# A change to a kernel

A Trainium2 kernel in raw Bass. Each change is traced through the code before it is run; then its result is given, and at the end why.

## The inputs

From the reference program:

~~~python
kernel_name = 'mk_decoder_postln_d1_seqx_r4_0bc2cd'
~~~

The reference program's inputs, by name, type and shape:

~~~text
x: float32 [32, 112, 256]
ctx_1024: float32 [32, 375, 256]
mask_BxS2_bf1: bool [32, 375]
L0_attn_W_in: float32 [256, 256]
L0_attn_Kx: float32 [128, 1, 3]
L0_attn_Kz: float32 [128, 1, 3]
L0_attn_W_xproj: float32 [32, 128]
L0_attn_W_dt: float32 [128, 16]
L0_attn_b_dt: float32 [128]
L0_attn_A_log: float32 [128, 8]
L0_attn_D: float32 [128]
L0_attn_W_out: float32 [256, 256]
L0_xattn_Wq: float32 [256, 1024]
L0_xattn_Wk: float32 [256, 1024]
L0_xattn_Wv: float32 [256, 1024]
L0_xattn_Wo: float32 [1024, 256]
L0_xattn_inv_temp: float32 [16]
L0_ffn_Wr: float32 [256, 8]
L0_ffn_br: float32 [8]
L0_ffn_W1: float32 [8, 256, 1024]
L0_ffn_b1: float32 [8, 1024]
L0_ffn_W2: float32 [8, 1024, 256]
L0_ffn_b2: float32 [8, 256]
~~~

## The kernel

This version passes the check below. Parts that the changes do not touch are left out, as marked.

~~~python
from contextlib import ExitStack
import concourse.bass as bass
from concourse import mybir
F32 = mybir.dt.float32
BF16 = mybir.dt.bfloat16
I32 = mybir.dt.int32
U8 = mybir.dt.uint8
ALU = mybir.AluOpType
ACT = mybir.ActivationFunctionType
AX_X = mybir.AxisListType.X
B, T, C = 32, 112, 256
S2 = 375
KC = C // 128
INNER, NSTATE, RANK, TAPS = 128, 8, 16, 3
GB = 4
GROUPS = B // GB
GT = GB * T
# ... lines 18 to 22 left out
PAIRS = H // 2
SC, NSC = 125, 3
TOPK = 32
E = 8
# ... lines 27 to 30 left out
NT = CAP // 128
HALF = CAP // 2
CX = C + 4
GATE1, GATE2, WHERE, TOKEN = C, C + 1, C + 2, C + 3
TB = -(-KC * NT // 4)
# ... lines 36 to 44 left out
def wait_apart(eng, met, *waits):
    waits = [(sem, value if isinstance(value, int) else eng.to_reg(value)) for sem, value in waits]
    eng.wait_ge(met, 1)
    for sem, value in waits:
        eng.wait_ge(sem, value)
def decoder_kernel(nc, out, ins):
    ctx = ExitStack()
    with ctx:
        def sb(name, shape, dt=F32):
            return ctx.enter_context(nc.sbuf_tensor(name, shape, dt))
        xres = sb("xres", [T, B + 1, CX])
        ident_sb = sb("ident_sb", [128, 128])
        logits = sb("logits", [T, B, E])
        fin = nc.dram_tensor("fin", [2 * N, C], F32).ap()
        xg = nc.dram_tensor("xg", [E * CAP, CX], F32).ap()
        routing = Routing(nc, ctx, xres, logits, xg)
        with ExitStack() as att_ctx:
# ... lines 62 to 64 left out
            attention_phase(nc, xres, logits, ident_sb, att, ins["ctxT"], routing, ins["lower"])
        expert_phase(nc, routing, ident_sb, ins["W1"], ins["b1T"], ins["W2"], ins["b2"], fin, xg)
        final_phase(nc, xres, fin, out)
class Routing:
    def __init__(self, nc, ctx, xres, logits, xg):
        def sb(name, shape, dt=F32):
            return ctx.enter_context(nc.sbuf_tensor("r_" + name, shape, dt))
        def sem(name):
            return ctx.enter_context(nc.semaphore("r_" + name))
        self.xres, self.logits, self.xg = xres, logits, xg
# ... lines 75 to 87 left out
        self.before = sb("before", [T, E, B])
# ... lines 89 to 116 left out
    def choose(self, dve, chunk):
# ... lines 118 to 124 left out
        lg, rest, tmp = self.logits[:, lo:hi, :], self.rest[:, lo:hi, :], self.tmp[:, lo:hi, :]
# ... lines 126 to 135 left out
        step(dve.scalar_tensor_tensor(rest, pick[0], GONE, lg, ALU.mult, ALU.add))
# ... lines 137 to 141 left out
        step(dve.tensor_tensor(self.sel[:, lo:hi, :], pick[0], pick[1], ALU.add))
# ... lines 143 to 159 left out
    def rank_chunk(self, dve, chunk, bank):
# ... lines 161 to 166 left out
        count, upto, before, rank = self.count[chunk], self.upto[chunk], self.before[:, :, lo:hi], self.rank[:, lo:hi, :]
# ... lines 168 to 170 left out
        step(dve.tensor_tensor_scan(upto[:].rearrange("p e b -> p (e b)"), self.reset[chunk][:].rearrange("p e b -> p (e b)"),
                                    count[:].rearrange("p e b -> p (e b)"), 0.0, ALU.mult, ALU.add))
        step(dve.tensor_tensor(before, upto[:], count[:], ALU.subtract))
        if chunk:
            size = CHUNKS[0][1] - CHUNKS[0][0]
            step(dve.tensor_tensor(before, before, self.upto[0][:, :, size - 1:size].to_broadcast([T, E, nb]), ALU.add))
        dve.tensor_tensor(rank, bank[0:T, 0:be].rearrange("p (b e) -> p b e", e=E), before.rearrange("p e b -> p b e"),
                          ALU.add).then_inc(self.count_read, 1)
        dve.wait_ge(self.count_read, chunk + 1)
        for c in range(2):
            step(dve.tensor_tensor(self.tmp[:, lo:hi, :], rank, self.pick[c][:, lo:hi, :], ALU.mult))
            step(dve.tensor_reduce(rankc[:, c, :], self.tmp[:, lo:hi, :], AX_X, ALU.add))
        step(dve.tensor_scalar(over, rankc, float(CAP), float(E * CAP), ALU.is_ge, ALU.mult))
        step(dve.tensor_scalar(slot_f, self.where[:, :, lo:hi], -float(CAP), float(E * CAP), ALU.mult, ALU.add))
        step(dve.tensor_tensor(slot_f, slot_f, rankc, ALU.add))
        step(dve.tensor_tensor(self.slot[:, :, lo:hi], slot_f, over, ALU.add))
        xres = self.xres
        dve.wait_ge(self.exp_done, chunk + 1)
        step(dve.tensor_scalar(self.den[:, lo:hi], self.gap[:, lo:hi], 1.0, None, ALU.add))
# ... lines 190 to 194 left out
    def send(self, pool, b, c):
        pool.indirect_dma_start(self.xg, bass.IndirectOffsetOnAxis(ap=self.slot[:, c, b:b + 1], axis=0), self.xres[:, b, :], None,
                                bounds_check=E * CAP - 1, oob_is_err=False).then_inc(self.sent, 16)
class AttentionInputs:
    LOADS = 16 * 9
    def __init__(self, nc, ctx):
        def sb(name, shape, dt=F32):
            return ctx.enter_context(nc.sbuf_tensor("x_" + name, shape, dt))
        self.wq = sb("wq", [128, KC, INNERX])
        self.wk = sb("wk", [128, KC, INNERX])
        self.wv = sb("wv", [128, KC, INNERX])
        self.wo = sb("wo", [128, PAIRS, C])
        self.wr = sb("wr", [128, KC, E])
# ... lines 208 to 211 left out
        self.ctx = [sb(f"ctx_sb{i}", [128, KC, S2]) for i in range(2)]
        self.loaded = ctx.enter_context(nc.semaphore("x_att_loaded"))
        self.ctx_loaded = [ctx.enter_context(nc.semaphore(f"x_ctx_loaded{i}")) for i in range(2)]
    def load(self, sp, ins):
# ... lines 216 to 223 left out
        sp.dma_start(self.wo[:], rows(ins["Wo"])).then_inc(self.loaded, 16)
        sp.dma_start(self.wr[:], rows(ins["Wr"])).then_inc(self.loaded, 16)
# ... lines 226 to 229 left out
def state_space_phase(nc, xres, ident_sb, att, ins, xT, x, W_inT, Kx, Kz, W_xprojT, W_dtT, b_dt, A_log, D, W_outT, rows_sel, ident, fin, xg):
    ctx = ExitStack()
    with ctx:
        def sb(name, shape, dt=F32):
            return ctx.enter_context(nc.sbuf_tensor("m_" + name, shape, dt))
        def ps(name, shape, dt=F32):
            return ctx.enter_context(nc.psum_tensor("m_" + name, shape, dt))
        def sem(name):
            return ctx.enter_context(nc.semaphore("m_" + name))
        w_in = sb("w_in", [128, KC, 2 * INNER])
# ... lines 240 to 242 left out
        w_out = sb("w_out", [INNER, 2, C])
# ... lines 244 to 253 left out
        xt = [sb(f"xt{i}", [128, KC, GT]) for i in range(2)]
# ... lines 255 to 266 left out
        summed = sb("summed", [T, GB, C])
# ... lines 268 to 274 left out
        o_ps = ps("o_ps", [T, 2, 512])
# ... lines 276 to 299 left out
        def is_first(k, below=1):
            return isinstance(k, int) and k < below
        block = ctx.enter_context(nc.Block())
        @block.sync
        def _(sp):
            def load(k, q):
                xt_src = xT.rearrange("(k p) n -> p k n", p=128)
                x_src = x.rearrange("b t c -> t b c")
                if isinstance(k, int):
                    sp.dma_start(xt[q][:], xt_src[:, :, k * GT:(k + 1) * GT]).then_inc(x_loaded[q], 16)
                    sp.dma_start(xres[:, k * GB:(k + 1) * GB, 0:C], x_src[:, k * GB:(k + 1) * GB, :]).then_inc(x_loaded[q], 16)
                else:
                    sp.dma_start(xt[q][:], xt_src[:, :, bass.ds(k * GT, GT)]).then_inc(x_loaded[q], 16)
                    sp.dma_start(xres[:, bass.ds(k * GB, GB), 0:C], x_src[:, bass.ds(k * GB, GB), :]).then_inc(x_loaded[q], 16)
# ... lines 314 to 331 left out
            for i in range(2 * N // (128 * BLANK_ROWS)):
                sp.dma_start(fin.rearrange("(i p r) c -> i p r c", p=128, r=BLANK_ROWS)[i], blank[:, :, 0:C]).then_inc(cleared, 16)
# ... lines 334 to 342 left out
        def _(pe):
            def h_product(k, half_k, q):
# ... lines 345 to 348 left out
                for half in range(2):
                    for c in range(KC):
                        mm = pe.matmul(h_ps[:, half, 0:GT], w_in[:, c, half * INNER:(half + 1) * INNER], xt[q][:, c, :],
                                       start=(c == 0), stop=(c == KC - 1))
                mm.then_inc(h_done, 1)
# ... lines 354 to 369 left out
            def out_product(k, q):
# ... lines 371 to 373 left out
                for b in range(GB):
                    at = slice((b % 2) * C, (b % 2 + 1) * C)
                    pe.matmul(o_ps[:, b // 2, at], y[:, b * T:(b + 1) * T], w_out[:, 0, :], start=True, stop=False)
                    mm = pe.matmul(o_ps[:, b // 2, at], xz[q][:, 1, b * T:(b + 1) * T], w_out[:, 1, :], start=False, stop=True)
                mm.then_inc(out_done, 1)
# ... lines 379 to 385 left out
            def step(a, nx):
# ... lines 387 to 404 left out
                for s in range(NSTATE):
# ... lines 406 to 408 left out
                    mm = pe.matmul(y_ps[:, 0:GT], ident_sb[:], drive[:, s, :], start=False, stop=(s == NSTATE - 1))
                mm.then_inc(ysum_done, 1)
# ... lines 411 to 414 left out
        def _(act):
            def pad_copy(k):
# ... lines 417 to 419 left out
                for half in range(2):
                    act.activation(pad[:, half, :, 1:T + 1], h_ps[:, half, 0:GT].rearrange("p (b t) -> p b t", b=GB),
                                   ACT.Copy).then_inc(pad_done, 1)
# ... lines 423 to 428 left out
            def low_rank(k):
# ... lines 430 to 433 left out
                act.activation(dt_sb[DT_AT:DT_AT + RANK, :], y_ps[DT_AT:DT_AT + RANK, 0:GT], ACT.Copy).then_inc(dt_done, 1)
# ... lines 435 to 446 left out
            def y_copy(k):
# ... lines 448 to 450 left out
                act.activation(y[:], y_ps[:, 0:GT], ACT.Copy).then_inc(y_done, 1)
# ... lines 452 to 512 left out
        def _(dve):
            def convolve(k):
                for tap in range(TAPS):
                    for half in range(2):
# ... lines 517 to 524 left out
                        else:
                            dve.wait_ge(taps_done, k * 4 + (tap - 1) * 2 + half + 1)
                            dve.scalar_tensor_tensor(dst, src, w, dst, ALU.mult, ALU.add).then_inc(
                                taps_done if tap == 1 else conv_done, 1)
            def delta(k, part):
                if part == 0:
# ... lines 531 to 533 left out
                    dve.tensor_scalar(dl[:, 0, :], h_ps[:, 0, 0:GT], bdt[:, 0:1], SOFTPLUS_CAP, ALU.add, ALU.min).then_inc(dcap_done, 1)
                if part == 1:
                    dve.wait_ge(exp_done, k + 1)
                    dve.tensor_scalar(dl[:, 3, :], dl[:, 1, :], 1.0, -1.0, ALU.add, ALU.add).then_inc(um_done, 1)
# ... lines 538 to 540 left out
                if part == 3:
                    dve.wait_ge(dfix_done, k + 1)
                    dve.wait_ge(log_done, k + 1)
                    dve.tensor_tensor(dl[:, 3, :], dl[:, 2, :], dl[:, 3, :], ALU.add).then_inc(dsum_done, 1)
# ... lines 545 to 547 left out
            def norm(k, part):
                if part == 0:
# ... lines 550 to 552 left out
                    for h in range(2):
                        if isinstance(k, int):
                            xr = xres[:, k * GB + 2 * h:k * GB + 2 * h + 2, 0:C]
                        else:
                            xr = xres[:, bass.ds(k * GB + 2 * h, 2), 0:C]
                        last = dve.tensor_tensor(summed[:, 2 * h:2 * h + 2, :], o_ps[:, h, :].rearrange("p (b c) -> p b c", b=2),
                                                 xr, ALU.add)
                    last.then_inc(res_done, 1)
                if part == 1:
                    dve.wait_ge(res_done, k + 1)
                    for b in range(GB):
                        last = dve.bn_stats(stats[:, b, :], summed[:, b, :])
# ... lines 565 to 570 left out
                if part == 3:
                    dve.wait_ge(mv_done, k + 1)
                    dve.tensor_scalar(veps[:], mv[:, :, 1], LN_EPS, None, ALU.add).then_inc(veps_done, 1)
                if part == 4:
                    dve.wait_ge(rstd_done, k + 1)
                    for b in range(GB):
                        if isinstance(k, int):
                            xr = xres[:, k * GB + b, 0:C]
                        else:
                            xr = xres[:, bass.ds(k * GB + b, 1), 0:C].rearrange("p b c -> p (b c)")
                        last = dve.tensor_scalar(xr, summed[:, b, :], mv[:, b, 0:1], rstd[:, b:b + 1], ALU.subtract, ALU.mult)
                    last.then_inc(norm_done, 1)
            def project(a):
# ... lines 584 to 599 left out
                dve.scalar_tensor_tensor(atmp[:, 1, :], alog[:], 0.0, atmp[:, 0, :], ALU.max, ALU.add).then_inc(set_done, 1)
                dve.wait_ge(set_done, 3)
                dve.tensor_scalar(aneg[:], atmp[:, 1, :], 1e-4, -1.0, ALU.add, ALU.mult).then_inc(ready, 1)
# ... lines 603 to 605 left out
            def step(a, nx):
# ... lines 607 to 631 left out
                dve.tensor_tensor_scan(drive[:].rearrange("p s t -> p (s t)"), decay[q][:].rearrange("p s t -> p (s t)"),
                                       drive[:].rearrange("p s t -> p (s t)"), 0.0, ALU.mult, ALU.add).then_inc(scan_done, 1)
# ... lines 634 to 654 left out
def attention_phase(nc, xres, logits, ident_sb, att, ctxT, routing, lower):
    ctx = ExitStack()
    with ctx:
        def sb(name, shape, dt=F32):
            return ctx.enter_context(nc.sbuf_tensor("x_" + name, shape, dt))
        def ps(name, shape, dt=F32):
            return ctx.enter_context(nc.psum_tensor("x_" + name, shape, dt))
        def sem(name):
            return ctx.enter_context(nc.semaphore("x_" + name))
        wq, wk, wv, wo, wr, br_sb, temp = att.wq, att.wk, att.wv, att.wo, att.wr, att.br, att.temp
# ... lines 665 to 667 left out
        xT = sb("xT_att", [128, KC, T])
        qT = sb("qT", [128, PAIRS, T])
        kT = sb("kT", [128, PAIRS, S2])
        v = sb("v", [SC, NSC, H, DH + 1])
        work = sb("work", [T, 2, S2])
        top = sb("top", [T, 2, 2, TOPK])
        s_sb = sb("s_sb", [T, 4, S2])
        prob = sb("prob", [T, 4, S2])
        nmax = sb("nmax", [T, 4])
        full_sum = sb("full_sum", [T, H])
        kept = sb("kept", [T, 2, S2])
        total = sb("total", [T, H])
        rtotal = sb("rtotal", [T, H])
        pT = sb("pT", [SC, 2, NSC, T])
        o = sb("o", [T, 8, DH])
        oT = sb("oT", [128, PAIRS, T])
        summed = sb("summed_att", [T, C])
        stats = sb("stats_att", [T, 6])
        mv = sb("mv_att", [T, 2])
        veps = sb("veps_att", [T, 1])
        rstd = sb("rstd_att", [T, 1])
        neghalf = sb("neghalf_att", [T, 1])
        x_stage = sb("x_stage", [T, C])
        x2 = sb("x2", [T, C])
        x2T = sb("x2T", [128, KC, T])
        s_ps = ps("s_ps", [T, 2, 512])
        pT_ps = ps("pT_ps", [SC, 2, 512])
        o_ps = ps("o_ps", [T, 2, 512])
        w_ps = ps("w_ps", [128, 2, 512])
        masked = sem("masked")
        wq_done = sem("wq_done")
        half_done = sem("att_half_done")
        xT_done, xT_copied = sem("xT_done"), sem("xT_copied")
        kq_done, kq_copied = sem("kq_done"), sem("kq_copied")
        v_done, v_copied = sem("v_done"), sem("v_copied")
        s_done, s_copied, max_done, rep_done = sem("s_done"), sem("s_copied"), sem("max_done"), sem("rep_done")
        nmax_done, exp_done, kept_done, p_done = sem("nmax_done"), sem("exp_done"), sem("kept_done"), sem("p_done")
        pT_done, pT_copied, pv_done = sem("pT_done"), sem("pT_copied"), sem("pv_done")
        total_done, rtotal_done, o_done = sem("total_done"), sem("rtotal_done"), sem("o_done")
        oT_done, oT_copied, wo_done = sem("oT_done"), sem("oT_copied"), sem("wo_done")
        sum_done, stats_done, mv_done = sem("sum_done"), sem("stats_done_att"), sem("mv_done_att")
        veps_done, rstd_done, x2_done = sem("veps_done_att"), sem("rstd_done_att"), sem("x2_done")
        x2T_done, x2T_copied = sem("x2T_done"), sem("x2T_copied")
# ... lines 711 to 716 stand in the diff
            with eng.Fori(0, (B - 1 - LAST) // 2) as i:
                batch((2 * i + 1, i, 1), (2 * i + 2, i + 1, 0), True, True)
                batch((2 * i + 2, i + 1, 0), (2 * i + 3, i + 1, 1), True, True)
            for n in range(B - LAST, B):
                batch((n, n // 2, n % 2), (n + 1, (n + 1) // 2, (n + 1) % 2), True, n < B - 1)
            lead_out((B - 1, B // 2 - 1, 1))
        def is_routed(b):
            return isinstance(b[0], int) and b[0] == B - LAST
        block = ctx.enter_context(nc.Block())
        @block.sync
        def _(sp):
            src = ctxT.rearrange("b (k p) s -> b p k s", p=128)
            sp.dma_start(routing.lower[:], lower).then_inc(routing.lower_loaded, 16)
            with sp.Fori(0, B // 2 - 1) as i:
                for p in range(2):
                    sp.wait_ge(loaded, LOADS)
                    sp.wait_ge(v_done, (2 * i + p) * PAIRS + PAIRS)
                    sp.dma_start(ctx_sb[p][:], src[bass.ds(2 * i + p + 2, 1)].rearrange("b p k s -> p (b k) s")).then_inc(
                        ctx_loaded[p], 16)
        @block.tensor
        def _(pe):
            def x_transpose(b):
                n, _, _ = b
                pe.wait_ge(stage_done, n + 1)
                for k in range(KC):
                    mm = pe.transpose(w_ps[:, 1, k * T:(k + 1) * T], x_stage[:, k * 128:(k + 1) * 128], ident_sb[0:T, 0:T])
                mm.then_inc(xT_done, 1)
            def keys_queries(b, p):
# ... lines 745 to 749 left out
                for k in range(KC):
                    pe.matmul(w_ps[:, 0, 0:S2], wk[:, k, p * 128:(p + 1) * 128], ctx_sb[par][:, k, :],
                              start=(k == 0), stop=(k == KC - 1))
                for k in range(KC):
                    mm = pe.matmul(w_ps[:, 0, 384:384 + T], wq[:, k, p * 128:(p + 1) * 128], xT[:, k, :],
                                   start=(k == 0), stop=(k == KC - 1))
                mm.then_inc(kq_done, 1)
            def values(b, p):
                n, half, par = b
                pe.wait_ge(v_copied, n * PAIRS + p)
                for c in range(NSC):
                    for k in range(KC):
                        mm = pe.matmul(w_ps[0:SC, 1, c * 128:(c + 1) * 128], ctx_sb[par][:, k, c * SC:(c + 1) * SC],
                                       wv[:, k, p * 128:(p + 1) * 128], start=(k == 0), stop=(k == KC - 1))
                mm.then_inc(v_done, 1)
            def scores(b, p):
                n, _, _ = b
                for hh in range(2):
# ... lines 768 to 770 left out
                    if not (isinstance(n, int) and n == 0 and h < 2):
                        pe.wait_ge(s_copied, n * H + (h - 1))
                    pe.matmul(s_ps[:, hh, 0:S2], pick[:, bass.ds(n, 1), :].rearrange("p b t -> p (b t)"), mask_bias[:],
# ... lines 774 to 777 left out
            def prob_transpose(b, p, hh):
# ... lines 779 to 781 left out
                if not (isinstance(n, int) and n == 0 and h < 2):
                    pe.wait_ge(pT_copied, n * H + (h - 1))
                for c in range(NSC):
                    mm = pe.transpose(pT_ps[:, hh, c * T:(c + 1) * T], prob[:, h % 4, c * SC:(c + 1) * SC], ident_sb[0:T, 0:T])
                mm.then_inc(pT_done, 1)
            def prob_values(b, p, hh):
# ... lines 788 to 790 left out
                if hh == 0:
                    pe.wait_ge(v_copied, n * PAIRS + p + 1)
                if h % 8 == 0:
                    pe.wait_ge(o_done, n * 2 + h // 8)
                for c in range(NSC):
                    at = slice(h % 4 * (DH + 1), (h % 4 + 1) * (DH + 1))
                    mm = pe.matmul(o_ps[:, h % 8 // 4, at], pT[:, hh, c, :], v[:, c, h, :],
                                   start=(c == 0), stop=(c == NSC - 1))
                if hh == 1:
                    mm.then_inc(pv_done, 1)
            def out_transpose(b, half):
                n, _, _ = b
                pe.wait_ge(o_done, n * 2 + half + 1)
                for q in range(4):
                    mm = pe.transpose(w_ps[:, 1, q * T:(q + 1) * T], o[:, 2 * q:2 * q + 2, :].rearrange("p h d -> p (h d)"),
                                      ident_sb[0:T, 0:T])
                mm.then_inc(oT_done, 1)
# ... lines 808 to 815 stand in the diff
                pe.wait_ge(x2_done, n + 1)
                for k in range(KC):
                    mm = pe.transpose(w_ps[:, 1, k * T:(k + 1) * T], x2[:, k * 128:(k + 1) * 128], ident_sb[0:T, 0:T])
                mm.then_inc(x2T_done, 1)
            def router(b):
# ... lines 821 to 827 stand in the diff
            def lead_in(b):
                pe.wait_ge(loaded, LOADS)
                x_transpose(b)
                pe.wait_ge(wq_done, 1)
                pe.wait_ge(masked, 2)
                for p in range(PAIRS):
                    keys_queries(b, p)
                    if p > 1:
                        values(b, p - 2)
                pe.wait_ge(v_copied, PAIRS - 2)
                x_transpose((1, 0, 1))
                scores(b, 0)
            def batch(b, nb, has_prev, has_next):
                for j in range(PAIRS):
                    prev, p = (b, j - 1) if j else (before(b), PAIRS - 1)
                    prev2, p2 = (b, j - 2) if j > 1 else (before(b), PAIRS - 2 + j)
                    if j > 1 or has_prev:
                        prob_values(prev2, p2, 1)
                    if j < PAIRS - 1:
                        scores(b, j + 1)
                    elif has_next:
                        scores(nb, 0)
                    if has_next:
                        keys_queries(nb, j)
                    if j or has_prev:
                        prob_transpose(prev, p, 0)
                    if j < 2:
                        if j == 0:
                            pe.wait_ge(xT_copied, b[0] + 2)
# ... lines 857 to 880 stand in the diff
                    if j == 4 and has_prev:
                        if has_next:
# ... lines 883 to 896 stand in the diff
                        x_transpose((nb[0] + 1, None, None))
            def lead_out(b):
                prob_values(b, PAIRS - 2, 1)
                prob_transpose(b, PAIRS - 1, 0)
                prob_transpose(b, PAIRS - 1, 1)
                prob_values(b, PAIRS - 1, 0)
                prob_values(b, PAIRS - 1, 1)
                pe.wait_ge(oT_copied, 2 * b[0] + 1)
                out_transpose(b, 1)
                out_project(b)
                x2_transpose(b)
                router(b)
            run(pe, batch, lead_in, lead_out)
        @block.scalar
        def _(act):
            def x_copy(n):
                act.wait_ge(xT_done, n + 1)
                act.wait_ge(kq_done, n * PAIRS)
                act.activation(xT[:].rearrange("p k t -> p (k t)"), w_ps[:, 1, 0:KC * T], ACT.Copy).then_inc(xT_copied, 1)
            def keys_queries(b, p):
                n, _, _ = b
                act.wait_ge(kq_done, n * PAIRS + p + 1)
                if not (isinstance(n, int) and n == 0):
                    act.wait_ge(s_done, (n - 1) * H + 2 * p + 2)
                act.activation(kT[:, p, :], w_ps[:, 0, 0:S2], ACT.Copy)
                act.activation(qT[:, p, :], w_ps[:, 0, 384:384 + T], ACT.Copy).then_inc(kq_copied, 1)
            def values(b, p):
                n, _, _ = b
                act.wait_ge(v_done, n * PAIRS + p + 1)
                if not (isinstance(n, int) and n == 0):
                    act.wait_ge(pv_done, (n - 1) * PAIRS + p + 1)
                act.activation(v[:, :, 2 * p:2 * p + 2, 0:DH],
                               w_ps[0:SC, 1, 0:NSC * 128].rearrange("p (c h d) -> p c h d", c=NSC, h=2),
                               ACT.Copy).then_inc(v_copied, 1)
            def prob_copy(b, p, hh):
# ... lines 932 to 934 left out
                if not (isinstance(n, int) and n == 0 and p == 0):
                    act.wait_ge(pv_done, n * PAIRS + p)
                act.activation(pT[:, hh, :, :].rearrange("p c t -> p (c t)"), pT_ps[:, hh, 0:NSC * T], ACT.Copy).then_inc(pT_copied, 1)
            def score_copy(b, p, hh):
# ... lines 939 to 941 left out
                if not (isinstance(n, int) and n == 0 and h < 4):
                    act.wait_ge(kept_done, n * H + (h - 3))
                act.activation(s_sb[:, h % 4, :], s_ps[:, hh, 0:S2], ACT.Copy).then_inc(s_copied, 1)
            def exps(b, p, hh):
                n, _, _ = b
                h = 2 * p + hh
                act.wait_ge(nmax_done, n * H + h + 1)
                if not (isinstance(n, int) and n == 0 and h < 4):
                    act.wait_ge(pT_done, n * H + (h - 3))
                act.activation(prob[:, h % 4, :], s_sb[:, h % 4, :], ACT.Exp, bias=nmax[:, h % 4:h % 4 + 1], scale=scale,
                               accum_out=full_sum[:, h:h + 1]).then_inc(exp_done, 1)
            def out_copy(b, half):
                n, _, _ = b
                act.wait_ge(oT_done, n * 2 + half + 1)
                if not (isinstance(n, int) and n == 0):
                    act.wait_ge(wo_done, n)
                act.activation(oT[:, 4 * half:4 * half + 4, :].rearrange("p q t -> p (q t)"), w_ps[:, 1, 0:4 * T],
                               ACT.Copy).then_inc(oT_copied, 1)
            def x2_copy(b):
                n, _, _ = b
                act.wait_ge(x2T_done, n + 1)
                act.activation(x2T[:].rearrange("p k t -> p (k t)"), w_ps[:, 1, 0:KC * T], ACT.Copy).then_inc(x2T_copied, 1)
            def before(b):
                return (b[0] - 1, None, None)
            def lead_in(b):
                x_copy(0)
                for p in range(PAIRS):
                    keys_queries(b, p)
                    if p > 1:
                        values(b, p - 2)
                x_copy(1)
                score_copy(b, 0, 0)
                score_copy(b, 0, 1)
            def batch(b, nb, has_prev, has_next):
                for j in range(PAIRS):
                    prev, p = (b, j - 1) if j else (before(b), PAIRS - 1)
                    exps(b, j, 0)
                    exps(b, j, 1)
                    if j < PAIRS - 1:
                        score_copy(b, j + 1, 0)
                    elif has_next:
                        score_copy(nb, 0, 0)
                    if has_next:
                        keys_queries(nb, j)
                    if j or has_prev:
                        prob_copy(prev, p, 0)
                    if j < PAIRS - 1:
                        score_copy(b, j + 1, 1)
                    elif has_next:
                        score_copy(nb, 0, 1)
                    if j < 2:
                        values(b, PAIRS - 2 + j)
                    elif has_next:
                        values(nb, j - 2)
                    if j or has_prev:
                        prob_copy(prev, p, 1)
                    if j == 2 and is_routed(b):
                        routing.exps(act, 0)
                    if j == 1 and has_prev:
                        out_copy(before(b), 1)
                    if j == 4 and has_prev:
                        x2_copy(before(b))
                    if j == 6:
                        out_copy(b, 0)
                    if j == PAIRS - 1 and has_next:
                        x_copy(nb[0] + 1)
            def lead_out(b):
                prob_copy(b, PAIRS - 1, 0)
                prob_copy(b, PAIRS - 1, 1)
                out_copy(b, 1)
                x2_copy(b)
            run(act, batch, lead_in, lead_out)
        @block.gpsimd
        def _(pool):
            pool.memset(neghalf[:], -0.5).then_inc(half_done, 1)
            pool.wait_ge(half_done, 1)
            def stage(n):
                pool.wait_ge(half_done, 1)
                pool.wait_ge(xT_done, n)
                pool.tensor_copy(x_stage[:], xres[:, bass.ds(n, 1), 0:C].rearrange("p b c -> p (b c)")).then_inc(stage_done, 1)
            def lead_in(b):
                stage(0)
                stage(1)
                routing.pool_tables(pool)
            def keep(n):
                pool.wait_ge(half_done, 1)
                pool.wait_ge(x2_done, n + 1)
                pool.tensor_copy(xres[:, bass.ds(n, 1), 0:C].rearrange("p b c -> p (b c)"), x2[:]).then_inc(x2_kept, 1)
# ... lines 1030 to 1032 left out
            def keep_mask(b, p, hh):
                n, _, _ = b
                waits = [(max_done, n * 64 + p * 8 + 6 + hh + 1)]
                if not (isinstance(n, int) and n == 0 and p == 0):
# ... lines 1037 to 1046 left out
            def max_negate(b, j, hh):
                n, _, _ = b
                h = 2 * j + hh
                if not (isinstance(n, int) and n == 0 and h < 4):
                    pool.wait_ge(exp_done, n * H + (h - 3))
                wait_apart(pool, half_done, (max_done, n * 64 + j * 8 + hh + 1))
                pool.tensor_scalar(nmax[:, h % 4:h % 4 + 1], top[:, j % 2, hh, 0:1], -scale, 0.0, ALU.mult, ALU.add).then_inc(
                    nmax_done, 1)
            def before(b):
                return (b[0] - 1, None, None)
            def batch(b, nb, has_prev, has_next):
                n = b[0]
                for j in range(PAIRS):
                    prev, p = (b, j - 1) if j else (before(b), PAIRS - 1)
                    if j or has_prev:
# ... lines 1062 to 1064 left out
                    if j or has_prev:
# ... lines 1066 to 1068 left out
                    if j == 3 and has_prev:
                        norm(n - 1)
                    if j == 5 and has_prev:
                        keep(n - 1)
                    if j == 5 and has_next:
                        stage(n + 2)
                    if isinstance(n, int) and n >= B - LAST:
# ... lines 1076 to 1090 left out
        def _(dve):
            def half_out(b, half, part):
# ... lines 1093 to 1095 left out
                o_half = o_ps[:, :, 0:4 * (DH + 1)].rearrange("p k (h d) -> p k h d", d=DH + 1)
                if part == 0:
                    dve.wait_ge(pv_done, n * PAIRS + 4 * half + 4)
                    dve.scalar_tensor_tensor(total[:, hs].rearrange("p (k h) -> p k h", k=2),
                                             full_sum[:, hs].rearrange("p (k h) -> p k h", k=2), 1e-8, o_half[:, :, :, DH],
                                             ALU.mult, ALU.add).then_inc(total_done, 1)
                if part == 1:
                    dve.wait_ge(total_done, m)
                    dve.reciprocal(rtotal[:, hs], total[:, hs]).then_inc(rtotal_done, 1)
                if part == 2:
                    dve.wait_ge(rtotal_done, m)
                    dve.wait_ge(oT_done, m - 1)
                    dve.tensor_tensor(o[:].rearrange("p (k h) d -> p k h d", k=2), o_half[:, :, :, 0:DH],
                                      rtotal[:, hs].rearrange("p (k h) -> p k h", k=2).unsqueeze(3).to_broadcast([T, 2, 4, DH]),
                                      ALU.mult).then_inc(o_done, 1)
            def residual(b, part):
                n, _, _ = b
# ... lines 1113 to 1119 stand in the diff
                if part == 2:
                    dve.wait_ge(wq_done, 1)
                    dve.wait_ge(stats_done, n + 1)
                    dve.bn_aggr(mv[:], stats[:]).then_inc(mv_done, 1)
                if part == 3:
                    dve.wait_ge(mv_done, n + 1)
                    dve.tensor_scalar(veps[:], mv[:, 1:2], LN_EPS, None, ALU.add).then_inc(veps_done, 1)
                if part == 4:
                    dve.wait_ge(rstd_done, n + 1)
                    dve.tensor_scalar(x2[:], summed[:], mv[:, 0:1], rstd[:, 0:1], ALU.subtract, ALU.mult).then_inc(x2_done, 1)
# ... lines 1130 to 1136 stand in the diff
            def lead_in(b):
                dve.memset(v[:, :, :, DH:DH + 1], 1.0)
                dve.memset(mask_bias[:], 0.0).then_inc(masked, 1)
                dve.wait_ge(masked, 1)
                dve.wait_ge(loaded, LOADS)
                dve.tensor_scalar(mask_bias[0:B, :], mask_u8[:], 1.0, 1e30, ALU.subtract, ALU.mult).then_inc(masked, 1)
                for k in range(KC):
                    w = wq[:, k, :].rearrange("p (h d) -> p h d", h=H)
                    last = dve.tensor_tensor(w, w, temp[:].unsqueeze(2).to_broadcast([128, H, DH]), ALU.mult)
                last.then_inc(wq_done, 1)
                routing.dve_tables(dve)
            def batch(b, nb, has_prev, has_next):
                n = b[0]
                for j in range(PAIRS):
                    if is_routed(b) and j == 1:
                        routing.choose(dve, 0)
                    if is_routed(b) and j == 4:
                        routing.rank_chunk(dve, 0, w_ps[:, 1, :])
                    for r in range(TOPK // 8):
                        for hh in range(2):
                            h = 2 * j + hh
                            src = s_sb[:, h % 4, :] if r == 0 else work[:, hh, :]
                            if r == 0:
                                wait_apart(dve, wq_done, (s_copied, n * H + h + 1))
                            else:
                                wait_apart(dve, wq_done, (rep_done, n * 48 + j * 6 + 2 * (r - 1) + hh + 1))
                            dve.max(top[:, j % 2, hh, 8 * r:8 * r + 8], src).then_inc(max_done, 1)
                        if j == 1 and has_prev and r < 3:
                            half_out(before(b), 1, r)
                        if j == 5 and r < 3:
                            half_out(b, 0, r)
                        if r == TOPK // 8 - 1:
                            break
                        for hh in range(2):
                            h = 2 * j + hh
# ... lines 1172 to 1181 stand in the diff
                            logit_copy(before(b))
            def lead_out(b):
                for part in range(3):
                    half_out(b, 1, part)
                for part in range(5):
                    residual(b, part)
                logit_copy(b)
            run(dve, batch, lead_in, lead_out)
            dve.wait_ge(x2_kept, B)
            dve.wait_ge(lg_copied, B)
def expert_phase(nc, routing, ident_sb, W1, b1T, W2, b2, fin, xg):
    ctx = ExitStack()
    with ctx:
        def sb(name, shape, dt=F32):
            return ctx.enter_context(nc.sbuf_tensor("e_" + name, shape, dt))
        def ps(name, shape, dt=F32):
            return ctx.enter_context(nc.psum_tensor("e_" + name, shape, dt))
        def sem(name):
            return ctx.enter_context(nc.semaphore("e_" + name))
        w1 = [sb(f"w1_{i}", [128, KC, HID]) for i in range(2)]
        w2 = [sb(f"w2_{i}", [128, HM, C]) for i in range(2)]
        b1_sb = [sb(f"b1_{i}", [128, HM]) for i in range(2)]
        b2_sb = sb("b2_sb", [128, E, C])
        rows = [sb(f"rows{i}", [128, NT, CX]) for i in range(2)]
        rowsT = [sb(f"rowsT{i}", [128, KC, CAP]) for i in range(2)]
        hT = sb("hT", [128, HM, CAP])
        ysum = sb("ysum_e", [128, 2, C])
        yrow = [sb(f"yrow{i}", [128, NT, C]) for i in range(2)]
# ... lines 1210 to 1230 left out
        def _(sp):
            sp.dma_start(b2_sb[:], b2.rearrange("(a e) c -> a e c", a=1).to_broadcast([128, E, C])).then_inc(consts, 16)
# ... lines 1233 to 1239 left out
            with sp.Fori(0, E // 2 - 1) as i:
                for p in range(2):
# ... lines 1242 to 1244 left out
                    sp.dma_start(w1[p][:], w1_v[bass.ds(e + 2, 1)].rearrange("e p k h -> p (e k) h")).then_inc(e_loaded[p], 16)
                    sp.dma_start(b1_sb[p][:], b1T[bass.ds(e + 2, 1)].rearrange("e p m -> p (e m)")).then_inc(e_loaded[p], 16)
                    sp.wait_ge(y_done, NT * e + NT)
                    sp.dma_start(w2[p][:], w2_v[bass.ds(e + 2, 1)].rearrange("e p k h -> p (e k) h")).then_inc(e_loaded[p], 16)
                    sp.wait_ge(y_sent[p], 16 * NT * (i + 1))
                    sp.dma_start(rows[p][:], xg_v[bass.ds(e + 2, 1)].rearrange("e p i c -> p (e i) c")).then_inc(rows_loaded[p], 16)
# ... lines 1251 to 1253 left out
        def _(pool):
# ... lines 1255 to 1259 left out
            with pool.Fori(0, E // 2) as i:
                for p in range(2):
                    for t in range(NT):
                        wait_apart(pool, routing.slots_done, (y_scaled, (2 * i + p) * NT + t + 1))
                        pool.indirect_dma_start(fin, bass.IndirectOffsetOnAxis(ap=target[p][:, t:t + 1], axis=0),
                                                yrow[p][:, t, :], None, bounds_check=bound, oob_is_err=False).then_inc(y_sent[p], 16)
        @block.tensor
        def _(pe):
            pe.wait_ge(consts, 16)
            routing.counts(pe, 1, t_ps[:, 0, :])
            def turn(p, e, i):
                pe.wait_ge(rows_loaded[p], 16 * (i + 1))
                q = 0
                for k in range(KC):
                    for t in range(NT):
                        if q % 4 == 0:
                            n = e * TB + q // 4
                            if isinstance(n, int) and n < 2:
# ... lines 1278 to 1280 left out
                        mm = pe.transpose(t_ps[:, (q // 4) % 2, (q % 4) * 128:(q % 4 + 1) * 128], rows[p][:, t, k * 128:(k + 1) * 128], ident_sb[:])
                        q += 1
                        if q % 4 == 0 or q == KC * NT:
                            mm.then_inc(rt_done, 1)
            def expert(p, e, i, last):
                pe.wait_ge(e_loaded[p], 48 * (i + 1))
                pe.wait_ge(rt_copied, (e + 1) * TB)
                for m in range(HM):
                    for half in range(2):
                        n = e * 16 + 2 * m + half
                        if not (isinstance(n, int) and n < 4):
                            pe.wait_ge(h_copied, n - 3)
                        for k in range(KC):
                            mm = pe.matmul(h_ps[:, (2 * m + half) % 4, 0:HALF], w1[p][:, k, m * 128:(m + 1) * 128],
                                           rowsT[p][:, k, half * HALF:(half + 1) * HALF], start=(k == 0), stop=(k == KC - 1))
                        mm.then_inc(h_done, 1)
                if not last:
                    turn(1 - p, e + 1, i + p)
                for t in range(NT):
                    n = e * NT + t
                    if not (isinstance(n, int) and n < 2):
# ... lines 1302 to 1304 left out
                    for m in range(HM):
                        mm = pe.matmul(y_ps[:, (p * NT + t) % 2, 0:C], hT[:, m, t * 128:(t + 1) * 128], w2[p][:, m, :],
                                       start=(m == 0), stop=(m == HM - 1))
                    mm.then_inc(y_done, 1)
# ... lines 1309 to 1316 left out
        def _(act):
            routing.exps(act, 1)
            def turn(p, e):
                q = 0
                done = 0
                while q < KC * NT:
                    k = min(4, KC * NT - q)
                    act.wait_ge(rt_done, e * TB + done + 1)
                    if done == 0 and not (isinstance(e, int) and e < 2):
                        act.wait_ge(h_done, (e - 1) * 16)
                    flat = rowsT[p][:].rearrange("p k n -> p (k n)")
                    act.activation(flat[:, q * 128:(q + k) * 128], t_ps[:, done % 2, 0:k * 128], ACT.Copy).then_inc(rt_copied, 1)
# ... lines 1329 to 1347 left out
        def _(dve):
            routing.choose(dve, 1)
            routing.rank_chunk(dve, 1, t_ps[:, 0, :])
            def fates(p, e, i):
                gates = [rows[p][:, :, at] for at in (GATE1, GATE2)]
                if isinstance(e, int):
                    first = routing.first[:, e:e + 1]
                else:
                    first = routing.first[:, bass.ds(e, 1)]
# ... lines 1357 to 1359 left out
                dve.tensor_scalar(is_second[p][:], is_first[p][:], -1.0, 1.0, ALU.mult, ALU.add)
                dve.tensor_tensor(part_w[p][:, 0, :], is_first[p][:], gates[0], ALU.mult).then_inc(fate_done, 1)
                dve.wait_ge(fate_done, 3 * e + 2)
                if not isinstance(i, int) or i > 0:
                    dve.wait_ge(y_sent[p], 16 * NT * i)
                dve.scalar_tensor_tensor(target[p][:], is_second[p][:], float(N), rows[p][:, :, TOKEN], ALU.mult, ALU.add)
                dve.tensor_tensor(part_w[p][:, 1, :], is_second[p][:], gates[1], ALU.mult).then_inc(fate_done, 1)
                dve.wait_ge(fate_done, 3 * e + 3)
                dve.tensor_tensor(weight[p][:], part_w[p][:, 0, :], part_w[p][:, 1, :], ALU.add).then_inc(weight_done, 1)
            def expert(p, e, i):
                fates(p, e, i)
                for t in range(NT):
                    dve.wait_ge(y_done, e * NT + t + 1)
                    if not (isinstance(e, int) and e == 0 and t < 2):
                        dve.wait_ge(y_scaled, e * NT + (t - 1))
                    dve.tensor_tensor(ysum[:, (p * NT + t) % 2, :], y_ps[:, (p * NT + t) % 2, 0:C], b2_of(e), ALU.add).then_inc(y_added, 1)
                    if t == 0:
                        dve.wait_ge(weight_done, e + 1)
                        if not isinstance(i, int) or i > 0:
# ... lines 1379 to 1381 left out
            def b2_of(e):
                if isinstance(e, int):
                    return b2_sb[:, e, :]
                return b2_sb[:, bass.ds(e, 1), :].rearrange("p e c -> p (e c)")
# ... lines 1386 to 1390 left out
def final_phase(nc, xres, fin, out):
    ctx = ExitStack()
    with ctx:
        def sb(name, shape, dt=F32):
            return ctx.enter_context(nc.sbuf_tensor("f_" + name, shape, dt))
        def sem(name):
            return ctx.enter_context(nc.semaphore("f_" + name))
        part = sb("part", [T, GROUPS, 2, GB, C])
# ... lines 1399 to 1420 left out
        def _(pool):
# ... lines 1422 to 1426 left out
            for g in range(GROUPS):
                pool.wait_ge(loaded[g], 32)
                pool.tensor_tensor(part[:, g, 0], part[:, g, 0], part[:, g, 1], ALU.add).then_inc(add1_done, 1)
# ... lines 1430 to 1442 left out
        def _(dve):
            def residual(g):
                dve.wait_ge(add1_done, g + 1)
                dve.tensor_tensor(part[:, g, 0], part[:, g, 0], xres[:, g * GB:(g + 1) * GB, 0:C], ALU.add).then_inc(add2_done, 1)
# ... lines 1447 to 1449 left out
            residual(0)
            for g in range(GROUPS):
# ... lines 1452 to 1455 left out
                if g + 1 < GROUPS:
                    residual(g + 1)
# ... lines 1458 to 1464 left out
                dve.tensor_scalar(veps[:, g], mv[:, g, :, 1], LN_EPS, None, ALU.add).then_inc(veps_done, 1)
            shifts(GROUPS - 2)
            shifts(GROUPS - 1)
def kernel(**inputs):
# ... lines 1469 to 1481 left out
    arrays = {
        "x": a["x"],
        "xT": a["x"].reshape(N, C).T,
# ... lines 1485 to 1517 left out
    out = nc.dram_tensor("out_0", (B, T, C), F32, kind="ExternalOutput").ap()
# ... lines 1519 to 1521 left out
~~~

## The check

Each version is built for the chip and then run in the instruction-level simulator with its race detector on. The run must end, and the outputs must be finite and agree with the reference within bounds. A version can fail by a data race, a semaphore race, a deadlock, NaN or inf, wrong values, a read of memory that it has not written, or a refusal by the build. The simulator fills memory that was never written with NaN and refuses most reads of bytes that still belong to an earlier tile.

## Change 1, to the kernel above

~~~diff
--- before.py
+++ after.py
@@ -711,6 +711,7 @@
         stage_done, x2_kept = sem("stage_done"), sem("x2_kept")
         lg_done, lg_copied = sem("lg_done"), sem("lg_copied")
         scale = float(DH) ** -0.5
+        OUT_AT, LG_AT = 272, 272 + C // 2
         def run(eng, batch, lead_in, lead_out):
             lead_in((0, 0, 0))
             batch((0, 0, 0), (1, 0, 1), False, True)
@@ -808,8 +809,10 @@
             def out_project(b):
                 n, _, _ = b
                 pe.wait_ge(oT_copied, n * 2 + 2)
-                for p in range(PAIRS):
-                    mm = pe.matmul(w_ps[0:T, 1, 0:C], oT[:, p, :], wo[:, p, :], start=(p == 0), stop=(p == PAIRS - 1))
+                for k in range(2):
+                    for p in range(PAIRS):
+                        mm = pe.matmul(o_ps[:, k, OUT_AT:OUT_AT + C // 2], oT[:, p, :], wo[:, p, k * C // 2:(k + 1) * C // 2],
+                                       start=(p == 0), stop=(p == PAIRS - 1))
                 mm.then_inc(wo_done, 1)
             def x2_transpose(b):
                 n, _, _ = b
@@ -821,7 +824,7 @@
                 n, _, _ = b
                 pe.wait_ge(x2T_copied, n + 1)
                 for k in range(KC):
-                    mm = pe.matmul(w_ps[0:T, 1, 0:E], x2T[:, k, :], wr[:, k, :], start=(k == 0), stop=(k == KC - 1))
+                    mm = pe.matmul(o_ps[:, 0, LG_AT:LG_AT + E], x2T[:, k, :], wr[:, k, :], start=(k == 0), stop=(k == KC - 1))
                 mm.then_inc(lg_done, 1)
             def before(b):
                 return (b[0] - 1, None, None)
@@ -857,24 +860,24 @@
                         values(b, PAIRS - 2 + j)
                     elif has_next:
                         if j == 2 and has_prev:
-                            pe.wait_ge(sum_done, b[0])
+                            pe.wait_ge(oT_copied, b[0] * 2)
                         if j == 4 and is_routed(b):
                             pe.wait_ge(routing.count_read, 1)
                         if j == 5 and has_prev:
                             pe.wait_ge(x2T_copied, b[0])
-                        if j == 6 and has_prev:
-                            pe.wait_ge(lg_copied, b[0])
                         if j == 7:
                             pe.wait_ge(oT_copied, b[0] * 2 + 1)
                         values(nb, j - 2)
                     if j or has_prev:
                         prob_transpose(prev, p, 1)
+                    if j == 2 and has_prev:
+                        out_project(before(b))
+                    if j or has_prev:
                         prob_values(prev, p, 0)
                     copied = b[0] * PAIRS + PAIRS - 1 + j
                     if j == 1 and has_prev:
                         pe.wait_ge(v_copied, copied)
                         out_transpose(before(b), 1)
-                        out_project(before(b))
                     if j == 3 and is_routed(b):
                         pe.wait_ge(v_copied, copied)
                         routing.counts(pe, 0, w_ps[:, 1, :])
@@ -883,14 +886,10 @@
                             pe.wait_ge(v_copied, copied)
                         x2_transpose(before(b))
                     if j == 5 and has_prev:
-                        if has_next:
-                            pe.wait_ge(v_copied, copied)
                         router(before(b))
                     if j == 6:
                         if has_next:
                             pe.wait_ge(v_copied, copied)
-                        else:
-                            pe.wait_ge(lg_copied, b[0])
                         out_transpose(b, 0)
                     if j == PAIRS - 1 and has_next:
                         pe.wait_ge(v_copied, copied)
@@ -1113,7 +1112,8 @@
                 xr = xres[:, bass.ds(n, 1), 0:C].rearrange("p b c -> p (b c)")
                 if part == 0:
                     dve.wait_ge(wo_done, n + 1)
-                    dve.tensor_tensor(summed[:], w_ps[0:T, 1, 0:C], xr, ALU.add).then_inc(sum_done, 1)
+                    dve.tensor_tensor(summed[:].rearrange("p (k c) -> p k c", k=2), o_ps[:, :, OUT_AT:OUT_AT + C // 2],
+                                      xr.rearrange("p (k c) -> p k c", k=2), ALU.add).then_inc(sum_done, 1)
                 if part == 1:
                     dve.wait_ge(sum_done, n + 1)
                     dve.bn_stats(stats[:], summed[:]).then_inc(stats_done, 1)
@@ -1130,7 +1130,7 @@
             def logit_copy(b):
                 n, _, _ = b
                 dve.wait_ge(lg_done, n + 1)
-                dve.tensor_tensor(logits[:, bass.ds(n, 1), :].rearrange("p b e -> p (b e)"), w_ps[0:T, 1, 0:E], br_sb[:],
+                dve.tensor_tensor(logits[:, bass.ds(n, 1), :].rearrange("p b e -> p (b e)"), o_ps[:, 0, LG_AT:LG_AT + E], br_sb[:],
                                   ALU.add).then_inc(lg_copied, 1)
             def before(b):
                 return (b[0] - 1, None, None)
@@ -1172,10 +1172,10 @@
                             src = s_sb[:, h % 4, :] if r == 0 else work[:, hh, :]
                             wait_apart(dve, wq_done, (max_done, n * 64 + j * 8 + 2 * r + hh + 1))
                             dve.match_replace(work[:, hh, :], top[:, j % 2, hh, 8 * r:8 * r + 8], src, GONE).then_inc(rep_done, 1)
-                        if j == 2 and has_prev and r < 2:
-                            residual(before(b), r)
-                        if j == 3 and has_prev and r < 2:
-                            residual(before(b), 2 + r)
+                        if j == 2 and has_prev and r == 2:
+                            residual(before(b), 0)
+                        if j == 3 and has_prev:
+                            residual(before(b), 1 + r)
                         if j == 4 and has_prev and r == 0:
                             residual(before(b), 4)
                         if j == 6 and has_prev and r == 0:
~~~

### Trace

**Step 1. Hunks in order.**
- Constants: `OUT_AT` = 272, `LG_AT` = 272 + 128 = 400.
- `out_project`: output moves from `w_ps` bank 1 to `o_ps[:, k, 272:400]`, k = 0, 1, eight matmuls per k; `wo_done` increments once, after k = 1.
- `router`: output moves to `o_ps[:, 0, 400:408]`.
- PE `batch`: at j = 2 the wait before `values` becomes `oT_copied >= 2n`, replacing `sum_done >= n`. The j = 6 wait on `lg_copied` goes. `out_project(before(b))` moves from j = 1 to j = 2, between `prob_transpose(prev, p, 1)` and `prob_values(prev, p, 0)`.
- PE: `router` at j = 5 loses its `v_copied` wait; at j = 6 the last batch loses `lg_copied`.
- DVE `residual` part 0 reads both `o_ps` banks as `[T, 2, 128]`; `logit_copy` reads `o_ps` bank 0.
- DVE schedule: part 0 moves to j = 2, r = 2; parts 1 to 3 to j = 3, `1 + r`.

**Step 2. Space and operands.** `o_ps` is `[T, 2, 512]` fp32, two banks of 2048 bytes. `wo` has 8 slots and j reaches 7, so PAIRS = 8 and H = 16. A pair fills 128 rows, so DH = 64. Heads use columns 0:260, projections 272:400, and logits 400:408. These are disjoint and inside 512. The DVE add has one PSUM input and one SBUF input, and both shapes are `[T, 2, 128]`. Both operands start at partition 0. The operands are legal.

**Step 3. Accumulation flags.** Could a new `start=True` wipe the bits of an open head group? The Trainium skill's PSUM page says that the first matmul clears the bits of the whole bank in its quadrants, leaving data alone. `prob_values` runs c = 0..2 contiguously, `out_project` p = 0..7 contiguously for each k, and `router` k = 0..1 contiguously. No group is open when another starts, and finished data survives.

**Step 4. `r` in residual.** Could `1 + r` reach part 4 at r = 3? The call stands below `if r == TOPK // 8 - 1: break`, so r is 0, 1 or 2 there. Parts 1, 2 and 3 run, and part 4 runs once at j = 4. Parts 1 to 3 wait for `sum_done`, `stats_done` and `mv_done` at n + 1.

**Step 5. `w_ps` bank 1 after the removed waits.** For b = 1:
- j = 1: `out_transpose(before, 1)` follows `v_copied >= copied`.
- j = 2: `values(nb, 0)` now follows `oT_copied >= 2`, the ACT read of that transpose.
- j = 4: `x2_transpose` follows `v_copied`; j = 5 `values` follows `x2T_copied >= 1`.
- j = 6: `values(nb, 4)` has its own `v_copied >= n * PAIRS + p`. The router no longer uses this bank, so `lg_copied` protects nothing there.
- Last batch, j = 6: `out_transpose(b, 0)` follows x2's transpose. Its reader is ordered by `x2T_copied` inside `router` at j = 5.

The routed batch keeps `count_read` before `values` at j = 4. `w_ps` is ordered.

**Step 6. Does the later projection deadlock?** DVE part 0 at j = 2, r = 2 waits for `wo_done >= n`. PE reaches that projection after `prob_transpose(b, 1, 1)`, whose probabilities need max values of pair 1, finished at DVE j = 1. `oT_copied >= 2n` comes from `out_copy(before(b), 1)` at ACT j = 1. ACT's j = 2 exps need r = 0 maxima of pair 2, issued before r = 2. The printed chain has no cycle; some Pool lines are left out.

**Step 7. Is the projection write safe against earlier DVE reads?** `out_project` waits for `oT_copied >= 2n' + 2` with n' = n - 1. That needs `oT_done`, which needs `o_done >= 2n' + 2`, incremented by the final `o_ps` read of `half_out`. This direction is ordered, in `lead_out` too.

**Step 8. PE writes after the projection against the DVE residual read.** In batch 1, PE finishes the k = 1 projection and sets `wo_done` to 1. It next issues `prob_values((1), 1, 0)`: h = 2, bank `2 % 8 // 4` = 0, columns 130:195. At the start of j = 3 it issues h = 3, bank 0, columns 195:260. The DVE read `o_ps[:, :, 272:400]`, released by `wo_done >= 1`, touches banks 0 and 1.

Which wait holds h = 2 until that read ends? The visible ones are `v_copied` when hh = 0, and `o_done` only for h % 8 == 0. Lines 788-790 are left out, but the data need there is the `pT` copy of heads 2 and 3. That chain comes from pair 1's maxima at DVE j = 1 and holds nothing of the j = 2, r = 2 read. No printed PE line waits for `sum_done` any longer.

Could a later dependency cover everything? Head 4 needs the r = 3 maxima of pair 2, which DVE issues after part 0; `keep_mask` waits for `max_done` at p * 8 + 6 + hh + 1. Bank 1 is thus held behind the read, but heads 2 and 3 in bank 0 are not.

**Step 9. Does distinct column range excuse it?** The PSUM page says that a TensorE write and a VectorE read in one bank and quadrant collide even at disjoint columns, and advises guarding by bank. Partitions 0:112 are shared by both accesses. This is an unordered bank conflict. The passing code's half reads of `o_ps` had `o_done` before heads 0 and 8.

**Step 10. Logits, same question.** At PE j = 5, h = 8 waits for `o_done >= 2n + 1`, then `router` writes bank 0. DVE reads it in `logit_copy` at j = 6, r = 0. PE j = 6 begins with `prob_values(b, 4, 1)`, h = 9, bank 0, columns 65:130, with no `lg_copied` wait. Pair 4's probabilities depend on DVE work at j = 4 and j = 5, not on its j = 6. This is a second unordered pair in bank 0. The router's next write follows the read through later `o_done` values, so the logits themselves are not overwritten.

**Step 11. Values.** No bytes overlap between the unordered pairs, so without bank checking the numbers would come out right. In actual time the DVE may reach r = 2 after heads 2 and 3 are written, so the clash depends on the schedule or on a detector that judges by ordering.

**Step 12. Weighing.** Space, flags, `w_ps` reuse and progress hold on the printed lines. The first expected fault is batch 1's residual read of `o_ps` bank 0 against PE's head 2 and 3 writes, with the logit read against head 9 behind it. The forecast is a PSUM bank race. The remaining doubt is whether the detector counts disjoint columns of one bank when the accesses may not meet in time.

Verdict before the run: it fails with a data race (chance of passing: 33 in 100).

### Result

The version failed with a data race.

~~~text
PsumBankConflict: PSUM bank conflict (core 0): DVE READ(x_o_ps) and the earlier PE WRITE(x_o_ps) both use PSUM bank 4, partitions 0-31, and nothing orders them: the earlier instruction is PE instruction #688 and engine DVE is only synchronized with PE instructions through #682.
Prior Instruction I-2066 :  PE Matmult out=[dt.float32@x_o_ps_set+195:[[1024, 112], [1, 65]]] in=[dt.float32@x_v_set+2275:[[3120, 125], [1, 65]], dt.float32@x_pT_set+560:[[672, 125], [1, 112]]] start_tensor_calc=False stop_tensor_calc=True tile_size=(128, 128) tile_position=(0, 0)  update:S[x_pv_done]++1
Current Instruction I-8914 : DVE TensorTensor out=[dt.float32@x_summed_att_set:[[256, 112], [1, 256]]] in=[dt.float32@x_o_ps_set+272:[[1024, 112], [512, 2], [1, 128]], dt.float32@xres_set:R[DVE_tmp_8919][[8580, 112], [1, 256]]] op=AluOpType.add  update:S[x_sum_done]++1
~~~

## Trying a fix

Step 8 found this: PE #688 is head 3's last matmul at `x_o_ps`+195, the DVE read at +272 is the residual, and DVE is ordered only through #682. PE needs `sum_done` before heads 2 and 3, and `lg_copied` before head 9, the pair in step 10.

~~~diff
--- before.py
+++ after.py
@@ -845,4 +845,6 @@
                     prev, p = (b, j - 1) if j else (before(b), PAIRS - 1)
                     prev2, p2 = (b, j - 2) if j > 1 else (before(b), PAIRS - 2 + j)
+                    if j == 6 and has_prev:
+                        pe.wait_ge(lg_copied, b[0])
                     if j > 1 or has_prev:
                         prob_values(prev2, p2, 1)
@@ -873,4 +875,5 @@
                     if j == 2 and has_prev:
                         out_project(before(b))
+                        pe.wait_ge(sum_done, b[0])
                     if j or has_prev:
                         prob_values(prev, p, 0)
~~~

Both reads now end before PE's next write to `o_ps`. The new risk is a cycle. DVE at j = 2 needs the scores that ACT copied before `oT_copied` reached 2n, and at j = 6 it needs scores that PE issued at j = 5, so neither wait should block itself. Each semaphore's next increment follows later PE work. Left-out Pool waits keep a small doubt about progress, but a pass is likely. Chance of passing: 89 in 100.

The patched version passed the check.

The pass confirms that both waits together order the accesses and that they do not deadlock; the patched version was not run on a chip. The patch cures the fault. It holds PE before head 2, and so before head 3, and before head 9 until DVE's reads have ended, and keeps both moves into `o_ps`. The `lg_copied` hunk was not tested alone; that wait could also stand directly after `router(before(b))`. The forecast's doubt concerned left-out Pool waits.

## Why change 1 failed

The deciding rule, from the message and the PSUM page, is that different engines sharing a bank and quadrant need ordering even at disjoint columns. The page says such an overlap raises `PSUM_COLLISION` and mostly returns wrong data to readers, so results on a chip can be wrong if the two accesses meet in time; that was not run.

Before the change, the projection used `w_ps` bank 1, and `pe.wait_ge(sum_done, b[0])` held the next `values`.

The trace in hindsight. Step 8 decided it, and step 9 supplied the rule. The result settles step 12's doubt: disjoint columns of one bank count, and missing order suffices.

Step 11 is false for a chip: "without bank checking the numbers would come out right". The PSUM page says colliding reads mostly return wrong data even at disjoint columns.

Step 8's claims about `pT` readiness and head 4 rest partly on left-out lines; the message names only head 3's write. No message showed step 10's logit read against head 9. The code bears it out, and the patched version orders that pair with its wait for `lg_copied`.

To carry over. When a matmul result moves into spare columns of a PSUM bank that PE keeps filling, check that a wait, direct or through other dependencies, orders the other engine's read before PE's next write anywhere in that bank and quadrant, since disjoint columns do not separate them.
